# A change to a kernel

A Trainium2 kernel in raw Bass. Each change is traced through the code before it is run; then its result is given, and at the end why.

## The inputs

From the reference program:

~~~python
kernel_name = 'mk_early_fusion_d2_tok_img256_r4_1a2104'
~~~

The reference program's inputs, by name, type and shape:

~~~text
x: float32 [128, 1, 224, 224]
txt: float32 [128, 32, 64]
L0_tok_W: float32 [7, 64]
L0_tok_b: float32 [64]
L0_attn_ln_w: float32 [64]
L0_attn_ln_b: float32 [64]
L0_attn_Wu: float32 [64, 128]
L0_attn_bu: float32 [128]
L0_attn_Wv: float32 [64, 128]
L0_attn_bv: float32 [128]
L0_attn_Wbase: float32 [64, 128]
L0_attn_bbase: float32 [128]
L0_attn_q_w: float32 [1, 128]
L0_attn_q_b: float32 [1, 128]
L0_attn_k_w: float32 [1, 128]
L0_attn_k_b: float32 [1, 128]
L0_attn_w_rel: float32 [2047]
L0_attn_Wo: float32 [128, 64]
L0_attn_bo: float32 [64]
L0_ffn_hl_w: float32 [4, 16, 64]
L0_ffn_hl_b: float32 [4, 16]
L0_ffn_wq: float32 [4, 4, 16, 16]
L0_ffn_wk: float32 [4, 16, 16]
L0_ffn_wv: float32 [4, 16, 16]
L0_ffn_gate_w: float32 [4, 4, 64]
L0_ffn_gate_b: float32 [4, 4]
L0_ffn_ln_g: float32 [16]
L0_ffn_ln_b: float32 [16]
L0_ffn_fc1_w: float32 [16, 16]
L0_ffn_fc1_b: float32 [16]
L0_ffn_fc2_w: float32 [16, 16]
L0_ffn_fc2_b: float32 [16]
L0_ffn_fnorm_g: float32 [16]
L0_ffn_fnorm_b: float32 [16]
L0_ffn_fgate_w: float32 [4, 64]
L1_attn_Wk: float32 [64, 64]
L1_attn_Wv: float32 [64, 64]
L1_attn_Wr: float32 [64, 64]
L1_attn_Wo: float32 [64, 64]
L1_attn_Wk_ffn: float32 [64, 256]
L1_attn_Wv_ffn: float32 [256, 64]
L1_attn_Wr_ffn: float32 [64, 64]
L1_attn_g1: float32 [64]
L1_attn_b1: float32 [64]
L1_attn_g2: float32 [64]
L1_attn_b2: float32 [64]
L1_attn_spatial_decay: float32 [64]
L1_attn_spatial_first: float32 [64]
L1_ffn_Wr: float32 [64, 64]
L1_ffn_br: float32 [64]
L1_ffn_W1: float32 [64, 64, 128]
L1_ffn_b1: float32 [64, 128]
L1_ffn_W2: float32 [64, 128, 64]
L1_ffn_b2: float32 [64, 64]
~~~

## The kernel

This version passes the check below. Parts that the changes do not touch are left out, as marked.

~~~python
from contextlib import ExitStack
import numpy as np
import concourse.bass as bass
from concourse import mybir
F32 = mybir.dt.float32
BF16 = mybir.dt.bfloat16
U32 = mybir.dt.uint32
ALU = mybir.AluOpType
ACT = mybir.ActivationFunctionType
AX_X = mybir.AxisListType.X
ds = bass.ds
B, IMG, TXT, D = 128, 224, 32, 64
GRID = 8
NTOK = GRID * GRID + TXT
P = 128
G = 4
NG = B // G
GC = G * D
FC = (G // 2) * NTOK
# ... lines 20 to 22 left out
NX = 64
SLOT = 128
NBLK = 2 * B * NTOK // SLOT + NX
# ... lines 26 to 35 stand in the diff
    eng.wait_ge(sem, value)
def grouped(eng, n, *stages, unroll=2):
    lmax = max(lag for lag, _ in stages)
    lo = -(-(lmax + 2) // unroll) * unroll
    def step(t, first, last):
        for lag, stage in stages:
            if isinstance(t, int) and not first <= t - lag < last:
                continue
            stage(t - lag, (t - lag) % unroll)
    for t in range(lo):
        step(t, 0, n)
    with eng.Fori(lo // unroll, n // unroll) as turn:
        for u in range(unroll):
            for lag, stage in stages:
                stage(turn * unroll + (u - lag), (u - lag) % unroll)
    for t in range(n, n + lmax):
        step(t, 0, n)
class Link:
    def __init__(self, eng, sem, g, per, at=0):
        self.eng, self.sem, self.base, self.per, self.n = eng, sem, g * per + at, per - at, 0
    def __call__(self, ins):
        self.n += 1
        assert self.n <= self.per
        ins.then_inc(self.sem, 1)
        self.eng.wait_ge(self.sem, self.base + self.n)
def build(nc, t_in, out):
    ctx = ExitStack()
    with ctx:
        def sb(name, shape, dt=F32):
            return ctx.enter_context(nc.sbuf_tensor(name, shape, dt))
        def sem(name):
            return ctx.enter_context(nc.semaphore(name))
        class Arena:
            def __init__(self, tile):
                self.tile, self.at = tile, 0
            def __call__(self, name, shape):
                n = int(np.prod(shape[1:]))
                t = self.tile[0:shape[0], self.at:self.at + n]
                self.at += n
                assert self.at <= self.tile.shape[1], name
                dims = " ".join(f"d{i}" for i in range(len(shape) - 1))
                sizes = {f"d{i}": v for i, v in enumerate(shape[1:])}
                return t if len(shape) == 2 else t.rearrange(f"p ({dims}) -> p {dims}", **sizes)
        PS = ctx.enter_context(nc.psum_tensor("PS", [P, 8, 512], F32))
# ... lines 80 to 82 left out
        H = sb("H", [NTOK, B * D])
        XR = sb("XR", [P, B * D])
        ident = sb("ident", [P, P])
        loads, late_loads, zeroed = [], [], []
        def weight(name, shape, *parts):
            w = sb(name, shape)
            for where, src in parts:
                loads.append((w[where], src))
            return w
# ... lines 92 to 94 left out
        every = slice(None)
# ... lines 96 to 162 left out
        def spread(v, reps, n):
            return bass.AP(v.tensor, v.offset, [[0, reps], [1, n]])
# ... lines 165 to 177 left out
        c_g1, c_b1, c_g2, c_b2, c_w, c_u = (both("c_" + n, t_in["L1_attn_" + n]) for n in
                                            ("g1", "b1", "g2", "b2", "spatial_decay", "spatial_first"))
        c_start = tabs("c_start", [P, FC])
        c_decay = tabs("c_decay", [P, FC])
        d_wr = diagonal("d_wr", t_in["L1_ffn_Wr"])
# ... lines 183 to 192 stand in the diff
        t0, ta, tb, tc, td = (Arena(arena) for _ in range(5))
        ximg = t0("ximg", [RB, 2, G, 2, IMG])
        Y1 = XR[0:RB, :].rearrange("p (c r n) -> p c r n", c=2, r=4)
# ... lines 196 to 199 left out
        ones = sb("ones", [1, P])
        mhalf = sb("mhalf", [P, 16])
        stat = sb("stat", [P, 2, 3, 8])
        rstd = sb("rstd", [P, 2, 8])
        xc = sb("xc", [P, 2, GC])
        sq = sb("sq", [P, 2, GC])
        xn = sb("xn", [P, 2, GC])
        xF = sb("xF", [P, 2, FC])
# ... lines 208 to 272 left out
        w1 = tc("w1", [P, FC])
        w2 = tc("w2", [P, FC])
        w3 = tc("w3", [P, FC])
        w4 = tc("w4", [P, FC])
        sy = tc("sy", [P, FC])
# ... lines 278 to 308 stand in the diff
        img_in = [sem("img_in0"), sem("img_in1")]
        const_set, mask_set = sem("const_set"), sem("mask_set")
        rows_done, rows_kept = sem("rows_done"), sem("rows_kept")
        cols_done, cols_kept = sem("cols_done"), sem("cols_kept")
        wrep_done, gsel_done = sem("wrep_done"), sem("gsel_done")
        tok_done, tok_kept = sem("tok_done"), sem("tok_kept")
        tokT_done, tokT_kept = sem("tokT_done"), sem("tokT_kept")
        hank_done, rope_chain, rope_set = sem("hank_done"), sem("rope_chain"), sem("rope_set")
        ln_chain = sem("ln_chain")
        ln_var, ln_rstd, ln_xn = sem("ln_var"), sem("ln_rstd"), sem("ln_xn")
        ln_xT, ln_xF = sem("ln_xT"), sem("ln_xF")
        a_proj, a_silu = sem("a_proj"), sem("a_silu")
        a_rope, a_kpart, a_ropec = sem("a_rope"), sem("a_kpart"), sem("a_ropec")
        a_qk_done, a_kern, a_kernc = sem("a_qk_done"), sem("a_kern"), sem("a_kernc")
        a_av, a_uo, a_wo_done, a_h = sem("a_av"), sem("a_uo"), sem("a_wo_done"), sem("a_h")
        (b_sx, b_sxF, b_vs, b_vx, b_pad, b_k, b_kk, b_q, b_qk, b_s, b_max, b_sub, b_exp, b_pt, b_ptk, b_av, b_avk, b_bt, b_den, b_o, b_om, b_oT, b_oF, b_gate, b_gd, b_ge, b_gs, b_m1, b_pw1, b_r1, b_hn, b_fxT, b_fxF, b_fc1, b_h1, b_fc2, b_y, b_yT, b_pw2, b_r2, b_fo, b_foT, b_foF, b_fg, b_wd, b_we, b_h, b_chain4, b_chain5) = map(sem, (
            "b_sx b_sxF b_vs b_vx b_pad b_k b_kk b_q b_qk b_s b_max b_sub b_exp b_pt b_ptk b_av b_avk b_bt b_den b_o b_om b_oT b_oF b_gate b_gd b_ge b_gs b_m1 b_pw1 b_r1 b_hn b_fxT b_fxF b_fc1 b_h1 b_fc2 b_y b_yT b_pw2 b_r2 b_fo b_foT b_foF b_fg b_wd b_we b_h b_chain4 b_chain5").split())
        (c_kv, c_kvS, c_chain, c_arg, c_exp, c_sy, c_wod, c_x1, c_x2, c_var2, c_rstd2, c_xn2, c_xT2, c_h2F, c_ff, c_krS, c_kkS, c_r2S, c_vfd, c_fc, c_h, tab_set) = map(sem, (
# ... lines 327 to 334 stand in the diff
        block = ctx.enter_context(nc.Block())
        x_img = t_in["x"].rearrange("(g i) o (c p) w -> g p (i o c) w", i=G, c=2)
        def bank(i, parts, cols):
            return PS[0:parts, i, 0:cols]
        def hgroup(g):
            return H[:, ds(g * GC, GC)]
        def ln_sums(eng, g, u, k):
            c = ln_chain
            c0 = k * NG * 5 + g * 5
            v = hgroup(g).rearrange("p (b d) -> p b d", d=D)
            s = stat[0:NTOK, u, 0, 0:G]
            m = stat[0:NTOK, u, 1, 0:G]
            xcg, sqg = xc[0:NTOK, u, :], sq[0:NTOK, u, :]
            eng.tensor_reduce(s, v, AX_X, ALU.add).then_inc(c, 1)
            eng.wait_ge(c, c0 + 1)
            eng.tensor_scalar(m, s, -1.0 / D, None, ALU.mult).then_inc(c, 1)
            eng.wait_ge(c, c0 + 2)
            eng.tensor_tensor(xcg.rearrange("p (b d) -> p b d", d=D), v,
                              m.unsqueeze(2).broadcast_to([NTOK, G, D]), ALU.add).then_inc(c, 1)
            eng.wait_ge(c, c0 + 3)
            eng.tensor_tensor(sqg, xcg, xcg, ALU.mult).then_inc(c, 1)
            eng.wait_ge(c, c0 + 4)
            eng.tensor_reduce(s, sqg.rearrange("p (b d) -> p b d", d=D), AX_X, ALU.add).then_inc(c, 1)
            eng.wait_ge(c, c0 + 5)
        @block.sync
# ... lines 360 to 366 stand in the diff
                         t_in["txt"].rearrange("b t d -> t b d")).then_inc(txt_in, 16)
            def load_images(g, u):
                wait(sp, rows_done, g - 1)
# ... lines 370 to 393 stand in the diff
                             H[:, c * CH * D:(c + 1) * CH * D].rearrange("p (b d) -> p b d", d=D)).then_inc(out_sem, 16)
            sp.wait_ge(out_sem, 16 * (B // CH))
        @block.tensor
        def _(pe):
# ... lines 398 to 448 left out
            def a_project(g, u):
# ... lines 450 to 459 left out
                for q in range(2):
                    mm = pe.matmul(PS[0:NTOK, V_, q * 256:(q + 1) * 256], xF[:, u, q * NTOK:(q + 1) * NTOK],
                                   a_wv[:, :, :].rearrange("p k e -> p (k e)"), start=False, stop=True,
                                   skip_group_check=True)
# ... lines 464 to 494 left out
            def to_features(src, dst_bank, rows=NTOK):
                for q in range(2):
                    mm = pe.transpose(PS[:, dst_bank, q * NTOK:(q + 1) * NTOK], src[:, q * P:(q + 1) * P],
                                      ident[0:NTOK, 0:NTOK])
                return mm
# ... lines 500 to 655 left out
            def c_transpose2(g, u):
                pe.wait_ge(c_xn2, g + 1)
                wait(pe, c_h2F, g)
                to_features(xn2[:, u, :], T2).then_inc(c_xT2, 1)
# ... lines 660 to 680 left out
            grouped(pe, NG, (1, c_transpose), (3, c_transpose2), (1, c_kvr), (3, c_mix), (2, c_out), (3, c_values))
            pe.wait_ge(c_h, NG)
# ... lines 683 to 721 stand in the diff
                wait(pe, e_h, g - 1)
                for k in range(EB):
                    mm = pe.matmul(PS[:, 2 + u % 2, k * SLOT:(k + 1) * SLOT], wx[0:D + 1, u, k, 0:NHX],
                                   xT[:, u % 2, k * SLOT:(k + 1) * SLOT], start=True, stop=True)
                mm.then_inc(e_up, 1)
            def e_output(g, u):
# ... lines 728 to 736 stand in the diff
        def _(act):
            act.wait_ge(weights_in, 16 * len(loads))
# ... lines 739 to 754 left out
            for k in range(B // 8):
                act.wait_ge(tokT_done, k + 1)
                act.activation(H[0:64, k * 512:(k + 1) * 512], bank(k % 2, 64, 512), ACT.Identity).then_inc(tokT_kept, 1)
            T_, B_, S_, U_, V_ = range(5)
            def a_features(g, u):
                act.wait_ge(ln_xT, g + 1)
                wait(act, a_proj, (g - 1) * 4)
                act.activation(xF[:, u, :], bank(T_, P, FC), ACT.Identity, bias=a_lnb[:, :],
                               scale=a_lnw[:, :]).then_inc(ln_xF, 1)
            def a_silus(g, u):
                wait(act, a_rope, g - 1)
                wait(act, a_uo, g - 1)
                for k, (bk, dst, bias) in enumerate(((B_, Bs, a_bb), (S_, Bw, a_bs), (U_, U, a_bu))):
                    act.wait_ge(a_proj, g * 4 + k + 1)
                    act.activation(dst[:, u, :], bank(bk, P, G * NTOK), ACT.Silu, bias=bias[:, :]).then_inc(a_silu, 1)
# ... lines 770 to 774 left out
            def copy_out(dst, src, **kw):
                return act.activation(dst, src, ACT.Identity, **kw)
# ... lines 777 to 849 left out
            act.wait_ge(tab_set, 3)
            T_, A_, R_, OO, T2, K0, K1, ZZ = range(8)
            def c_features(g, u):
                act.wait_ge(ln_xT, 2 * NG + g + 1)
                wait(act, c_kv, g - 1)
                act.activation(xF[:, u, :], bank(T_, P, FC), ACT.Identity, bias=c_b1[:, :], scale=c_g1[:, :]).then_inc(ln_xF, 1)
# ... lines 856 to 870 left out
            def c_relu2(g, u):
# ... lines 872 to 875 left out
                act.activation(r2S[:, :], PS[0:NTOK, ZZ, 0:GC], ACT.Tanh, scale=0.5).then_inc(c_r2S, 1)
                act.wait_ge(c_krS, g + 1)
                act.activation(kk2[:, :, :], kr[:, :, :], ACT.Square).then_inc(c_kkS, 1)
            grouped(act, NG, (1, c_features), (3, c_features2), (1, c_kvs), (3, c_relu2), (2, c_exps))
            act.wait_ge(c_h, NG)
# ... lines 881 to 908 stand in the diff
            pool.memset(mhalf[:, :], -0.5).then_inc(const_set, 1)
            pool.memset(Vx[:, :, :, :].rearrange("p a b c -> p (a b c)"), 0.0).then_inc(const_set, 1)
# ... lines 911 to 919 left out
            def a_power(g, u):
                pool.wait_ge(ln_var, g + 1)
                wait(pool, ln_xn, g - 1)
                pool.tensor_tensor(rstd[0:NTOK, u, 0:G], stat[0:NTOK, u, 2, 0:G], mhalf[0:NTOK, 0:G],
                                   ALU.pow).then_inc(ln_rstd, 1)
            def a_kparts(g, u):
                pool.wait_ge(a_silu, g * 4 + 2)
                wait(pool, a_rope, g - 1)
                for dst, src, tab in ((ka, Bs, rk[0]), (kb, Bw, rk[1])):
                    pool.tensor_tensor(dst[:, u, :].rearrange("p (b t) -> p b t", b=G),
                                       src[:, u, :].rearrange("p (b t) -> p b t", b=G),
                                       tab[:, :].unsqueeze(1).broadcast_to([P, G, NTOK]), ALU.mult).then_inc(a_kpart, 1)
            grouped(pool, NG, (0, a_power), (1, a_kparts))
            pool.wait_ge(a_h, NG)
            def b_power(g, u):
                pool.wait_ge(ln_var, NG + g + 1)
                wait(pool, ln_xn, NG + g - 1)
                pool.tensor_tensor(rstd[0:NTOK, u, 0:G], stat[0:NTOK, u, 2, 0:G], mhalf[0:NTOK, 0:G],
                                   ALU.pow).then_inc(ln_rstd, 1)
# ... lines 939 to 947 left out
            def b_weigh(g, u):
                pool.wait_ge(b_gs, g + 1)
                wait(pool, b_pw1, g)
                pool.tensor_tensor(M1[:, :].rearrange("p (m d) -> p m d", d=DH),
                                   OT[:, u, :, :].rearrange("p b (m d) -> p (b m) d", d=DH),
                                   gs[:, :].unsqueeze(2).broadcast_to([NTOK, G * NM, DH]), ALU.mult).then_inc(b_m1, 1)
            def b_pow1(g, u):
                pool.wait_ge(b_pw1, g + 1)
                pool.tensor_tensor(hst[:, 3, :], hst[:, 2, :], mhalf[0:NTOK, :], ALU.pow).then_inc(b_r1, 1)
            def b_pow2(g, u):
                pool.wait_ge(b_pw2, g + 1)
                pool.tensor_tensor(hst[:, 3, :], hst[:, 2, :], mhalf[0:NTOK, :], ALU.pow).then_inc(b_r2, 1)
# ... lines 960 to 962 left out
            def c_power(g, u):
                pool.wait_ge(ln_var, 2 * NG + g + 1)
                wait(pool, ln_xn, 2 * NG + g - 1)
                pool.tensor_tensor(rstd[0:NTOK, u, :], stat[0:NTOK, u, 2, :], mhalf[0:NTOK, 0:2 * G],
                                   ALU.pow).then_inc(ln_rstd, 1)
            def c_power2(g, u):
                pool.wait_ge(c_var2, g + 1)
                wait(pool, c_xn2, g - 1)
                pool.tensor_tensor(hst2[:, u, G:2 * G], hst2[:, u, 0:G], mhalf[0:NTOK, 0:G], ALU.pow).then_inc(c_rstd2, 1)
            grouped(pool, NG, (0, c_power), (2, c_power2))
            pool.wait_ge(c_h, NG)
# ... lines 974 to 999 stand in the diff
            n = 0
            for (w, b_), (ws, bs_), (t0, t1, t2) in (((a_qk[0], a_qk[1]), (a_qks[0], a_qks[1]), rq),
# ... lines 1002 to 1019 left out
            dve.wait_ge(tokT_kept, B // 8)
            dve.wait_ge(txt_in, 16)
            K_, O_, W_ = 5, 6, 7
            def a_ln(g, u):
                wait(dve, ln_rstd, g - 1)
                ln_sums(dve, g, u, 0)
                dve.tensor_scalar(stat[0:NTOK, u, 2, 0:G], stat[0:NTOK, u, 0, 0:G], (1 + EPS5) / D,
                                  EPS5 * EPS5, ALU.mult, ALU.add).then_inc(ln_var, 1)
            def a_norm(g, u):
                dve.wait_ge(ln_rstd, g + 1)
                wait(dve, ln_xT, g - 1)
# ... lines 1031 to 1221 left out
            def rows_of(t):
                return t.rearrange("p (b d) -> p b d", d=D)
            def c_ln(g, u):
                wait(dve, ln_rstd, 2 * NG + g - 1)
                ln_sums(dve, g, u, 2)
                s_ = stat[0:NTOK, u, 0, 0:G]
# ... lines 1228 to 1249 left out
            def c_wkv2(g, u):
# ... lines 1251 to 1264 left out
                dve.tensor_tensor(sy[:, :], w3[:, :], w2[:, :], ALU.mult).then_inc(c_sy, 1)
            def c_resid(g, u):
# ... lines 1267 to 1272 left out
                s_, m_ = hst2[:, u, 0:G], hst2[:, u, G:2 * G]
# ... lines 1274 to 1280 left out
                dve.tensor_scalar(s_, s_, 1.0 / D, EPS5, ALU.mult, ALU.add).then_inc(c_var2, 1)
            def c_norm2(g, u):
                dve.wait_ge(c_rstd2, g + 1)
                wait(dve, c_xT2, g - 1)
                dve.tensor_tensor(rows_of(xn2[:, u, :]), rows_of(hc2[:, u, :]),
                                  hst2[:, u, G:2 * G].unsqueeze(2).broadcast_to([NTOK, G, D]), ALU.mult).then_inc(c_xn2, 1)
            def c_end(g, u):
                dve.wait_ge(c_vfd, g + 1)
                link = Link(dve, c_fc, g, 3)
                link(dve.scalar_tensor_tensor(fT2[:, :], r2S[:, :], 1.0, PS[0:NTOK, ZZ, GC:2 * GC], ALU.add, ALU.mult))
                link(dve.scalar_tensor_tensor(fT2[:, :], fT2[:, :], 0.5, X2[:, u, :], ALU.mult, ALU.add))
                link(dve.tensor_tensor(hgroup(g), hgroup(g), fT2[:, :], ALU.add))
# ... lines 1293 to 1374 stand in the diff
                link(dve.tensor_tensor(rows_of(Y2g[:, t]), rows_of(Y2g[:, t]), gate[1], ALU.mult))
                link(dve.tensor_tensor(XR[0:NTOK, t], XR[0:NTOK, t], Y2g[:, t], ALU.add))
                dve.tensor_tensor(H[:, t], H[:, t], XR[0:NTOK, t], ALU.add).then_inc(d_comb, 1)
# ... lines 1378 to 1382 left out
def _constants():
# ... lines 1384 to 1396 left out
        sel[m, r, c] = 1
    half = E_ATT // 2
    inv = (10000.0 ** (-np.arange(half, dtype=np.float32) / np.float32(half))).astype(np.float32)
# ... lines 1400 to 1405 stand in the diff
    }
def kernel(**inputs):
# ... lines 1408 to 1410 left out
    arrays, t_in = {}, {}
# ... lines 1412 to 1414 left out
              "t_fc2_w": ("L0_ffn_fc2_w", (1, 0), (DH, DH)), "t_gate_w": ("L0_ffn_gate_w", (0, 2, 1), (NH, NE * DH, NE))}
    for name, (source, axes, shape) in turned.items():
        inputs[name] = np.ascontiguousarray(np.transpose(inputs[source], axes)).reshape(shape)
# ... lines 1418 to 1425 stand in the diff
        arrays[f"in_{name}_dram"] = a
        t_in[name] = nc.dram_tensor(f"in_{name}_dram", a.shape, mybir.dt.from_np(a.dtype), kind="ExternalInput").ap()
    out = nc.dram_tensor("out_0_dram", (B, NTOK, D), F32, kind="ExternalOutput").ap()
# ... lines 1429 to 1431 left out
~~~

## The check

Each version is built for the chip and then run in the instruction-level simulator with its race detector on. The run must end, and the outputs must be finite and agree with the reference within bounds. A version can fail by a data race, a semaphore race, a deadlock, NaN or inf, wrong values, a read of memory that it has not written, or a refusal by the build. The simulator fills memory that was never written with NaN and refuses most reads of bytes that still belong to an earlier tile.

## Change 1, to the kernel above

~~~diff
--- before.py
+++ after.py
@@ -26,10 +26,15 @@
 NHX = 128
 EB = 4
 CH = B // 4
+GD = 8
+NR = B // GD
+GDC = GD * D
+ROW = D + 1
+TRASH = 2 * B * NTOK
 NU = G * NH
 E_ATT = 128
 EPS5, EPS8 = 1e-5, 1e-8
-C_LINKS, D_LINKS = 14, 12
+C_LINKS = 14
 def wait(eng, sem, value):
     if isinstance(value, int) and value <= 0:
         return
@@ -183,10 +188,12 @@
         d_br = weight("d_br", [1, G, NX],
                       *[((every, b, every), t_in["L1_ffn_br"].rearrange("(o e) -> o e", o=1)) for b in range(G)])
         d_tri = weight("d_tri", [NTOK, NTOK], ((every, every), t_in["c_tri"][0:NTOK, 0:NTOK]))
-        d_trix = weight("d_trix", [NX, NX], ((every, every), t_in["c_tri"][0:NX, 0:NX]))
-        d_iota = weight("d_iota", [NTOK, NBLK], ((every, every), spread(t_in["c_iota"], NTOK, NBLK)))
+        d_iota = weight("d_iota", [P, NX], ((every, every), spread(t_in["c_iota"], P, NX)))
+        d_step = weight("d_step", [P, 9], ((every, every), t_in["c_step"]))
+        d_tokf = weight("d_tokf", [NTOK, B * 2], ((every, every), t_in["c_tok"]))
+        d_tok = sb("d_tok", [NTOK, NR, GD, 2], U32)
         d_trib = sb("d_trib", [NTOK, NTOK], BF16)
-        d_oneb = sb("d_oneb", [NTOK, 1], BF16)
+        d_oneb = sb("d_oneb", [NTOK, P], BF16)
         onesq = sb("onesq", [P, P])
         cmask = tabs("cmask", [NTOK, NE, NTOK // 2]).bitcast(BF16)
         identb = tabs("identb", [NTOK, NTOK // 2]).bitcast(BF16)
@@ -278,31 +285,43 @@
         fT = tc("fT", [NTOK, GC])
         def bf(name, n):
             return td(name, [NTOK, n // 2]).bitcast(BF16)
-        OH1, OH2, OHs = (bf(n, B * NX) for n in ("OH1", "OH2", "OHs"))
-        OD = td("OD", [NTOK, B * NX])
-        Lg = sb("Lg", [NTOK, 2, G, NX])
-        m8 = sb("m8", [NTOK, 2, G, 8])
-        i8 = sb("i8", [NTOK, 2, G, 8], U32)
+        OH = [bf(f"OH{u}", 2 * GD * NX) for u in range(2)]
+        OHs = [bf(f"OHs{u}", GD * NX) for u in range(2)]
+        dxc = td("dxc", [NTOK, 2, GDC])
+        dsq = td("dsq", [NTOK, GDC])
+        dxn = td("dxn", [NTOK, 2, GDC])
+        dxF = td("dxF", [P, 2, 2 * FC])
+        dst = td("dst", [NTOK, 2, 4, GD])
+        Lg = td("Lg", [NTOK, 2, GD, NX])
+        m8 = td("m8", [NTOK, 2, GD, 8])
+        i8 = td("i8", [NTOK, 2, GD, 8]).bitcast(U32)
+        TI = td("TI", [NTOK, 2, 2, GD])
+        slx = td("slx", [NTOK, GDC])
+        slg = td("slg", [NTOK, GDC])
+        slp = td("slp", [NTOK, 2, GDC])
+        TS_ = td("TS_", [NTOK, 2 * GD])
+        cc, cap, off = (td(n, [P, 2, NX]) for n in ("cc", "cap", "off"))
+        fill, offn, dif, capx, ccx = (td(n, [P, NX]) for n in ("fill", "offn", "dif", "capx", "ccx"))
+        over = td("over", [P, NX, 7])
+        nb = td("nb", [P, 2, NX + 1])
+        tab1, tab2, tabx = (td(n, [P, 2, NX]) for n in ("tab1", "tab2", "tabx"))
+        bex = td("bex", [P, 2])
+        SLu = sb("SLu", [NTOK, 2, 2, GD], U32)
         TV = sb("TV", [NTOK, 2, B])
-        TI = sb("TI", [NTOK, 2, B])
-        TS_ = sb("TS_", [NTOK, 2, B])
-        SLu = sb("SLu", [NTOK, 2, B], U32)
-        cnt = sb("cnt", [NX, 3, B])
-        cs = sb("cs", [NX, 8])
-        cmp = sb("cmp", [NX, NBLK])
-        blk = sb("blk", [1, NBLK])
         blku = sb("blku", [1, NBLK], U32)
+        XG = Arena(XR)("XG", [NTOK, 2, GD, 2, ROW])
         te = Arena(arena)
-        xb = te("xb", [P, 4, EB, D])
-        wx = te("wx", [P, 4, EB, NHX + D])
+        xb = te("xb", [P, 4, EB, ROW])
+        wx = te("wx", [P, 4, EB, NHX + 2 * D])
         xT = te("xT", [D + 1, 2, EB * SLOT])
         hT = te("hT", [P, 2, EB * SLOT])
         yb = te("yb", [P, 2, EB, D])
         Y2g = te("Y2g", [NTOK, B * D])
-        zt = sb("zt", [P, 1024])
+        zt = sb("zt", [P, 16, ROW])
+        ztf = sb("ztf", [P, 16])
         wpack = t_in["t_experts"]
-        XD = nc.dram_tensor("routed_rows", (NBLK * SLOT, D), F32, kind="Internal").ap()
-        YD = nc.dram_tensor("expert_rows", (NBLK * SLOT, D), F32, kind="Internal").ap()
+        XD = nc.dram_tensor("routed_rows", (NBLK * SLOT, ROW), F32, kind="Internal").ap()
+        YD = nc.dram_tensor("expert_rows", (TRASH + P, D), F32, kind="Internal").ap()
         weights_in = sem("weights_in")
         late_in, zeros_set = sem("late_in"), sem("zeros_set")
         txt_in = sem("txt_in")
@@ -327,8 +346,9 @@
             "c_kv c_kvS c_chain c_arg c_exp c_sy c_wod c_x1 c_x2 c_var2 c_rstd2 c_xn2 c_xT2 c_h2F c_ff c_krS c_kkS c_r2S c_vfd c_fc c_h tab_set").split())
         c_tab = sem("c_tab")
         out_sem = sem("out_sem")
-        (d_xr, d_lg, d_lgS, d_m8, d_i8, d_top, d_chain, d_diff, d_exp, d_oh, d_cnt, d_nblk, d_base, d_off, d_rank, d_rankS, d_slots, d_cmp, d_blkp, d_blk, zeros_out, scat, e_ones, e_xT, e_xTs, e_up, e_h, e_down, e_y, e_go, d_go, d_sum, d_comb) = map(sem, (
-            "d_xr d_lg d_lgS d_m8 d_i8 d_top d_chain d_diff d_exp d_oh d_cnt d_nblk d_base d_off d_rank d_rankS d_slots d_cmp d_blkp d_blk zeros_out scat e_ones e_xT e_xTs e_up e_h e_down e_y e_go d_go d_sum d_comb").split())
+        (d_lg, d_lgS, d_m8, d_i8, d_top, d_ohs, d_rank, d_book, d_cell, d_slots, d_rows, d_tokc, d_exp, d_diff, d_fin, d_blkp, d_blk, zt_set, zeros_out, e_ones, e_xT, e_xTs, e_up, e_h, e_down, e_y, e_go, d_comb) = map(sem, (
+            "d_lg d_lgS d_m8 d_i8 d_top d_ohs d_rank d_book d_cell d_slots d_rows d_tokc d_exp d_diff d_fin d_blkp d_blk zt_set zeros_out e_ones e_xT e_xTs e_up e_h e_down e_y e_go d_comb").split())
+        scat = [sem(f"scat{u}") for u in range(2)]
         e_in = [sem(f"e_in{u}") for u in range(4)]
         e_st = [sem(f"e_st{u}") for u in range(2)]
         gath = [sem(f"gath{c}") for c in range(4)]
@@ -360,7 +380,7 @@
         def _(sp):
             for dst, src in loads:
                 sp.dma_start(dst, src).then_inc(weights_in, 16)
-            sp.wait_ge(zeros_set, len(zeroed) + 1)
+            sp.wait_ge(zeros_set, len(zeroed))
             for dst, src in late_loads:
                 sp.dma_start(dst, src).then_inc(late_in, 16)
             sp.dma_start(H[GRID * GRID:NTOK, :].rearrange("p (b d) -> p b d", d=D),
@@ -370,24 +390,28 @@
                 sp.dma_start(ximg[:, u, :, :, :].rearrange("p i c w -> p (i c) w"),
                              x_img[ds(g, 1)].rearrange("o p n w -> p (o n) w")).then_inc(img_in[u], 16)
             grouped(sp, NG, (0, load_images))
-            sp.wait_ge(zeros_set, len(zeroed) + 1)
-            xd = XD.rearrange("(n p r) d -> n p (r d)", p=P, r=1024 // D)
+            sp.wait_ge(zt_set, 3)
+            xd = XD.rearrange("(n p r) d -> n p (r d)", p=P, r=16)
             for n in range(xd.shape[0]):
-                sp.dma_start(xd[n], zt[:, :]).then_inc(zeros_out, 16)
+                sp.dma_start(xd[n], zt[:, :, :].rearrange("p r d -> p (r d)")).then_inc(zeros_out, 16)
             def load_blocks(g, u):
-                wait(sp, e_down, g - 3)
+                wait(sp, e_st[u % 2], (g - 2 - u % 2) * 32)
                 sp.dma_start(xb[:, u, :, :], XD[ds(g * (EB * SLOT), EB * SLOT)].rearrange("(k p) d -> p k d", p=P)
                              ).then_inc(e_in[u], 16)
                 for k in range(EB):
                     e = sp.value_load(blku[0:1, ds(g * EB + k, 1)], min_val=0, max_val=NX - 1)
                     sp.dma_start(wx[:, u, k, :], wpack[ds(e, 1)].rearrange("o p w -> p (o w)")).then_inc(e_in[u], 16)
-            def store_blocks(g, u):
-                sp.wait_ge(e_y, g + 1)
-                sp.dma_start(YD[ds(g * (EB * SLOT), EB * SLOT)].rearrange("(k p) d -> p k d", p=P),
-                             yb[:, u % 2, :, :]).then_inc(e_st[u % 2], 16)
-            sp.wait_ge(scat, 16 * 2 * B)
+            for u in range(2):
+                sp.wait_ge(scat[u], 16 * B)
             sp.wait_ge(d_blk, 1)
-            grouped(sp, NBLK // EB, (0, load_blocks), (3, store_blocks), unroll=4)
+            grouped(sp, NBLK // EB, (0, load_blocks), unroll=4)
+            for st in e_st:
+                sp.wait_ge(st, 16 * NBLK // 2)
+            yd = YD[0:TRASH, :].rearrange("(k t b) d -> k t (b d)", k=2, t=NTOK)
+            for c in range(B // CH):
+                for k, dst in enumerate((XR, Y2g)):
+                    sp.dma_start(dst[0:NTOK, c * CH * D:(c + 1) * CH * D],
+                                 yd[k, :, c * CH * D:(c + 1) * CH * D]).then_inc(gath[c], 16)
             for c in range(B // CH):
                 sp.wait_ge(d_comb, c + 1)
                 sp.dma_start(out[c * CH:(c + 1) * CH].rearrange("b t d -> t b d"),
@@ -683,39 +707,43 @@
             def d_transpose(g, u):
                 pe.wait_ge(ln_xn, 3 * NG + g + 1)
                 wait(pe, ln_xF, 3 * NG + g)
-                to_features(xn[0:NTOK, u, :], 0).then_inc(ln_xT, 1)
+                for q in range(4):
+                    mm = pe.transpose(PS[:, 0, q * NTOK:(q + 1) * NTOK], dxn[:, u, q * P:(q + 1) * P], ident[0:NTOK, 0:NTOK])
+                mm.then_inc(ln_xT, 1)
             def d_logits(g, u):
                 pe.wait_ge(ln_xF, 3 * NG + g + 1)
                 wait(pe, d_lgS, g)
-                pe.matmul(bank(1, NTOK, G * NX), ones[:, 0:NTOK], d_br[:, :, :].rearrange("p b e -> p (b e)"),
+                pe.matmul(bank(1, NTOK, GD * NX), ones[:, 0:NTOK],
+                          d_br[:, :, :].rearrange("p b e -> p (b e)").unsqueeze(1).broadcast_to([1, GD // G, G * NX]),
                           start=True, stop=True)
-                for q in range(2):
-                    mm = pe.matmul(PS[0:NTOK, 1, q * 2 * NX:(q + 1) * 2 * NX], xF[:, u, q * NTOK:(q + 1) * NTOK],
+                for q in range(4):
+                    mm = pe.matmul(PS[0:NTOK, 1, q * 2 * NX:(q + 1) * 2 * NX], dxF[:, u, q * NTOK:(q + 1) * NTOK],
                                    flat(d_wr), start=False, stop=True, skip_group_check=True)
                 mm.then_inc(d_lg, 1)
-            grouped(pe, NG, (1, d_transpose), (1, d_logits))
-            pe.wait_ge(d_oh, 3)
-            for b in range(B):
-                mm = pe.matmul(PS[0:NX, 2, b:b + 1], OHs[:, b * NX:(b + 1) * NX], d_oneb[:, :], start=True, stop=True)
-            mm.then_inc(d_cnt, 1)
-            pe.wait_ge(d_nblk, 1)
-            pe.matmul(PS[0:NX, 3, 0:1], d_trix[:, :], cs[:, 0:1], start=True, stop=True).then_inc(d_base, 1)
-            pe.wait_ge(d_cmp, 1)
-            pe.matmul(PS[0:1, 3, 0:NBLK], onesq[0:NX, 0:1], cmp[:, :], start=True, stop=True).then_inc(d_blkp, 1)
-            pe.wait_ge(d_off, 1)
             def d_ranks(g, u):
-                wait(pe, d_rankS, g - 1)
-                pe.matmul(bank(4 + u, NTOK, 512), onesq[0:NX, 0:NTOK], OD[0:NX, ds(g * 512, 512)], start=True, stop=False)
-                pe.matmul(bank(4 + u, NTOK, 512), d_trib[:, :], OHs[:, ds(g * 512, 512)], start=False,
-                          stop=True).then_inc(d_rank, 1)
-            grouped(pe, B // 8, (0, d_ranks))
+                pe.wait_ge(d_ohs, g + 1)
+                wait(pe, d_slots, g - 1)
+                pe.matmul(bank(2 + u, NTOK, GD * NX), d_trib[:, :], OHs[u][:, :], start=True, stop=True)
+                for b in range(1, GD):
+                    pe.matmul(PS[0:NTOK, 2 + u, b * NX:GD * NX], d_oneb[:, 0:NTOK], OHs[u][:, 0:(GD - b) * NX],
+                              start=False, stop=True, skip_group_check=True)
+                for b in range(GD):
+                    mm = pe.matmul(bank(4 + u, P, NX), d_oneb[:, :], OHs[u][:, b * NX:(b + 1) * NX],
+                                   start=(b == 0), stop=(b == GD - 1))
+                mm.then_inc(d_rank, 1)
+            pe.wait_ge(tab_set, 5)
+            grouped(pe, NR, (1, d_transpose), (1, d_logits), (1, d_ranks))
+            pe.wait_ge(d_fin, 1)
+            for h in range(2):
+                mm = pe.matmul(PS[0:1, 6, h * P:(h + 1) * P], bex[:, h:h + 1], ident[:, :], start=True, stop=True)
+            mm.then_inc(d_blkp, 1)
             pe.wait_ge(e_ones, 2)
             def e_transpose(g, u):
                 pe.wait_ge(e_in[u], (g - u) * (4 * (1 + EB)) + 16 * (1 + EB))
                 wait(pe, e_xTs, g - 1)
                 pe.sem_inc(e_go, 1)
                 for k in range(EB):
-                    mm = pe.transpose(PS[0:D, u % 2, k * SLOT:(k + 1) * SLOT], xb[:, u, k, :], ident[:, :])
+                    mm = pe.transpose(PS[0:D, u % 2, k * SLOT:(k + 1) * SLOT], xb[:, u, k, 0:D], ident[:, :])
                 mm.then_inc(e_xT, 1)
             def e_hidden(g, u):
                 pe.wait_ge(e_xTs, g + 1)
@@ -728,9 +756,8 @@
                 pe.wait_ge(e_h, g + 1)
                 wait(pe, e_y, g - 1)
                 for k in range(EB):
-                    o = PS[:, 4 + u % 2, k * D:(k + 1) * D]
-                    pe.matmul(o, hT[:, u % 2, k * SLOT:(k + 1) * SLOT], wx[:, u, k, NHX:NHX + D], start=True, stop=False)
-                    mm = pe.matmul(o, onesq[96:97, :], wx[96:97, u, k, 0:D], start=False, stop=True)
+                    mm = pe.matmul(PS[:, 4 + u % 2, k * D:(k + 1) * D], hT[:, u % 2, k * SLOT:(k + 1) * SLOT],
+                                   wx[:, u, k, NHX:NHX + D], start=True, stop=True)
                 mm.then_inc(e_down, 1)
             grouped(pe, NBLK // EB, (0, e_transpose), (2, e_output), (1, e_hidden), unroll=4)
         @block.scalar
@@ -881,28 +908,32 @@
             def d_features(g, u):
                 act.wait_ge(ln_xT, 3 * NG + g + 1)
                 wait(act, d_lg, g - 1)
-                copy_out(xF[:, u, :], bank(0, P, FC)).then_inc(ln_xF, 1)
+                copy_out(dxF[:, u, :], bank(0, P, 2 * FC)).then_inc(ln_xF, 1)
+            def d_keep(g, u):
+                act.wait_ge(ln_xn, 3 * NG + g + 1)
+                wait(act, scat[u], (g - u) * (8 * 2 * GD))
+                copy_out(XG[:, u, :, :, 0:D], dxn[:, u, :].rearrange("p (b d) -> p b d", d=D).unsqueeze(2)
+                         .broadcast_to([NTOK, GD, 2, D])).then_inc(d_rows, 1)
             def d_logitsS(g, u):
                 act.wait_ge(d_lg, g + 1)
-                wait(act, d_i8, (g - 1) * G)
-                copy_out(Lg[:, u, :, :], bank(1, NTOK, G * NX).rearrange("p (b e) -> p b e", b=G)).then_inc(d_lgS, 1)
-            grouped(act, NG, (1, d_features), (1, d_logitsS))
+                wait(act, d_i8, (g - 1) * GD)
+                copy_out(Lg[:, u, :, :], bank(1, NTOK, GD * NX).rearrange("p (b e) -> p b e", b=GD)).then_inc(d_lgS, 1)
+            grouped(act, NR, (1, d_features), (1, d_logitsS), (1, d_keep))
             act.wait_ge(d_diff, 1)
             act.activation(TV[:, 1, :], TV[:, 1, :], ACT.Exp).then_inc(d_exp, 1)
             def e_rows(g, u):
                 act.wait_ge(e_xT, g + 1)
                 wait(act, e_up, g - 1)
                 copy_out(xT[0:D, u % 2, :], bank(u % 2, D, EB * SLOT)).then_inc(e_xTs, 1)
-            def e_out(g, u):
-                act.wait_ge(e_down, g + 1)
-                wait(act, e_st[u % 2], (g - u % 2) * 8)
-                copy_out(yb[:, u % 2, :, :], bank(4 + u % 2, P, EB * D).rearrange("p (k d) -> p k d", k=EB)).then_inc(e_y, 1)
-            grouped(act, NBLK // EB, (0, e_rows), (2, e_out), unroll=4)
+            grouped(act, NBLK // EB, (0, e_rows), unroll=4)
         @block.gpsimd
         def _(pool):
             for tile in zeroed:
                 pool.memset(tile[:], 0.0).then_inc(zeros_set, 1)
-            pool.memset(zt[:, :], 0.0).then_inc(zeros_set, 1)
+            pool.memset(zt[:, :, :].rearrange("p r d -> p (r d)"), 0.0).then_inc(zt_set, 1)
+            pool.memset(ztf[:, :], float(TRASH)).then_inc(zt_set, 1)
+            pool.wait_ge(zt_set, 2)
+            pool.tensor_copy(zt.bitcast(U32)[:, :, D], ztf[:, :]).then_inc(zt_set, 1)
             pool.memset(onesq[:, :], 1.0).then_inc(const_set, 1)
             pool.memset(d_oneb[:, :], 1.0).then_inc(const_set, 1)
             pool.memset(ones[:, :], 1.0).then_inc(const_set, 1)
@@ -974,26 +1005,27 @@
             def d_power(g, u):
                 pool.wait_ge(ln_var, 3 * NG + g + 1)
                 wait(pool, ln_xn, 3 * NG + g - 1)
-                pool.tensor_tensor(rstd[0:NTOK, u, 0:G], stat[0:NTOK, u, 2, 0:G], mhalf[0:NTOK, 0:G],
-                                   ALU.pow).then_inc(ln_rstd, 1)
-            def d_keep(g, u):
-                pool.wait_ge(ln_xn, 3 * NG + g + 1)
-                pool.tensor_copy(XR[0:NTOK, ds(g * GC, GC)], xn[0:NTOK, u, :]).then_inc(d_xr, 1)
-            grouped(pool, NG, (0, d_power), (1, d_keep))
-            pool.wait_ge(zeros_out, 16 * (NBLK * SLOT * D // (P * 1024)))
-            pool.wait_ge(d_slots, 1)
-            pool.wait_ge(d_xr, NG)
-            for b in range(B):
-                for k in range(2):
-                    pool.indirect_dma_start(XD, bass.IndirectOffsetOnAxis(SLu[:, k, b:b + 1], 0),
-                                            XR[0:NTOK, b * D:(b + 1) * D], None).then_inc(scat, 16)
-            pool.wait_ge(scat, 16 * 2 * B)
-            for st in e_st:
-                pool.wait_ge(st, 16 * (NBLK // EB // 2))
-            for b in range(B):
-                for k, dst in enumerate((XR, Y2g)):
-                    pool.indirect_dma_start(dst[0:NTOK, b * D:(b + 1) * D], None, YD,
-                                            bass.IndirectOffsetOnAxis(SLu[:, k, b:b + 1], 0)).then_inc(gath[b // CH], 16)
+                pool.tensor_tensor(dst[:, u, 3, :], dst[:, u, 2, :], mhalf[0:NTOK, 0:GD], ALU.pow).then_inc(ln_rstd, 1)
+            def d_label(g, u):
+                wait(pool, scat[u], (g - u) * (8 * 2 * GD))
+                pool.tensor_copy(XG.bitcast(U32)[:, u, :, :, D], d_tok[:, ds(g, 1), :, :].rearrange("p o b k -> p (o b) k")).then_inc(d_tokc, 1)
+            def d_scatter(g, u):
+                pool.wait_ge(d_slots, g + 1)
+                pool.wait_ge(d_rows, g + 1)
+                pool.wait_ge(d_tokc, g + 1)
+                for b in range(GD):
+                    for k in range(2):
+                        pool.indirect_dma_start(XD, bass.IndirectOffsetOnAxis(SLu[:, u, k, b:b + 1], 0),
+                                                XG[:, u, b, k, :], None).then_inc(scat[u], 16)
+            pool.wait_ge(zeros_out, 16 * (NBLK // 16))
+            pool.wait_ge(tab_set, 4)
+            grouped(pool, NR, (0, d_power), (1, d_label), (2, d_scatter))
+            def e_back(g, u):
+                pool.wait_ge(e_y, g + 1)
+                for k in range(EB):
+                    pool.indirect_dma_start(YD, bass.IndirectOffsetOnAxis(xb.bitcast(U32)[:, u, k, D:D + 1], 0),
+                                            yb[:, u % 2, k, :], None).then_inc(e_st[u % 2], 16)
+            grouped(pool, NBLK // EB, (2, e_back), unroll=4)
         @block.vector
         def _(dve):
             dve.wait_ge(weights_in, 16 * len(loads))
@@ -1293,82 +1325,114 @@
                 dve.sem_inc(c_h, 1)
             grouped(dve, NG, (2, c_wkv1), (0, c_ln), (2, c_wkv2), (3, c_end), (2, c_resid), (0, c_norm), (2, c_norm2))
             dve.wait_ge(c_h, NG)
-            def d_ln(g, u):
+            link = Link(dve, tab_set, 0, 5, 3)
+            link(dve.tensor_copy(d_tok[:, :, :, :].rearrange("p r b k -> p (r b k)"), d_tokf[:, :]))
+            link(dve.tensor_copy(d_trib[:, :], d_tri[:, :]))
+            link = Link(dve, c_tab, 0, 10, 5)
+            for t in (cc, cap, off, tabx):
+                link(dve.memset(t[:, :, :].rearrange("p a e -> p (a e)"), 0.0))
+            link(dve.memset(nb[:, :, :].rearrange("p a e -> p (a e)"), 0.0))
+            def sums_of(t):
+                return t.rearrange("p (b d) -> p b d", d=D)
+            def d_sums(g, u):
                 wait(dve, ln_rstd, 3 * NG + g - 1)
-                ln_sums(dve, g, u, 3)
-                dve.tensor_scalar(stat[0:NTOK, u, 2, 0:G], stat[0:NTOK, u, 0, 0:G], 1.0 / D, EPS5,
-                                  ALU.mult, ALU.add).then_inc(ln_var, 1)
+                link = Link(dve, ln_chain, g, 5)
+                link.base += 3 * NG * 5
+                v, s_, m_ = sums_of(H[:, ds(g * GDC, GDC)]), dst[:, u, 0, :], dst[:, u, 1, :]
+                link(dve.tensor_reduce(s_, v, AX_X, ALU.add))
+                link(dve.tensor_scalar(m_, s_, -1.0 / D, None, ALU.mult))
+                link(dve.tensor_tensor(sums_of(dxc[:, u, :]), v, m_.unsqueeze(2).broadcast_to([NTOK, GD, D]), ALU.add))
+                link(dve.tensor_tensor(dsq[:, :], dxc[:, u, :], dxc[:, u, :], ALU.mult))
+                link(dve.tensor_reduce(s_, sums_of(dsq[:, :]), AX_X, ALU.add))
+                dve.tensor_scalar(dst[:, u, 2, :], s_, 1.0 / D, EPS5, ALU.mult, ALU.add).then_inc(ln_var, 1)
             def d_norm(g, u):
                 dve.wait_ge(ln_rstd, 3 * NG + g + 1)
                 wait(dve, ln_xT, 3 * NG + g - 1)
-                wait(dve, d_xr, g - 1)
-                dve.tensor_tensor(rows_of(xn[0:NTOK, u, :]), rows_of(xc[0:NTOK, u, :]),
-                                  rstd[0:NTOK, u, 0:G].unsqueeze(2).broadcast_to([NTOK, G, D]), ALU.mult).then_inc(ln_xn, 1)
+                wait(dve, d_rows, g - 1)
+                dve.tensor_tensor(sums_of(dxn[:, u, :]), sums_of(dxc[:, u, :]),
+                                  dst[:, u, 3, :].unsqueeze(2).broadcast_to([NTOK, GD, D]), ALU.mult).then_inc(ln_xn, 1)
             def d_best(g, u):
                 dve.wait_ge(d_lgS, g + 1)
-                dve.sem_inc(d_go, 1)
-                for b in range(G):
+                for b in range(GD):
                     dve.max(out=m8[:, u, b, :], in_=Lg[:, u, b, :]).then_inc(d_m8, 1)
-                dve.wait_ge(d_m8, g * G + G)
-                dve.sem_inc(d_go, 1)
-                for b in range(G):
+                dve.wait_ge(d_m8, g * GD + GD)
+                for b in range(GD):
                     dve.max_index(out=i8[:, u, b, :], in_max=m8[:, u, b, :], in_values=Lg[:, u, b, :]).then_inc(d_i8, 1)
-                dve.tensor_copy(TV[:, :, ds(g * G, G)], m8[:, u, :, 0:2].rearrange("p b k -> p k b")).then_inc(d_top, 1)
-                dve.wait_ge(d_i8, g * G + G)
-                dve.tensor_copy(TI[:, :, ds(g * G, G)], i8[:, u, :, 0:2].rearrange("p b k -> p k b")).then_inc(d_top, 1)
-            grouped(dve, NG, (2, d_best), (0, d_ln), (0, d_norm))
-            dve.wait_ge(d_top, 2 * NG)
-            dve.tensor_copy(d_trib[:, :], d_tri[:, :]).then_inc(d_oh, 1)
+                dve.tensor_copy(TV[:, :, ds(g * GD, GD)], m8[:, u, :, 0:2].rearrange("p b k -> p k b"))
+                dve.wait_ge(d_i8, g * GD + GD)
+                dve.tensor_copy(TI[:, u, :, :], i8[:, u, :, 0:2].rearrange("p b k -> p k b")).then_inc(d_top, 1)
+                dve.wait_ge(d_top, g * 2 + 1)
+                wait(dve, d_rank, g - 1)
+                dve.tensor_tensor(OH[u][:, :].rearrange("p (m e) -> p m e", e=NX),
+                                  TI[:, u, :, :].rearrange("p k b -> p (k b)").unsqueeze(2).broadcast_to([NTOK, 2 * GD, NX]),
+                                  d_iota[0:NTOK, :].unsqueeze(1).broadcast_to([NTOK, 2 * GD, NX]), ALU.is_equal).then_inc(d_top, 1)
+                dve.wait_ge(d_top, g * 2 + 2)
+                dve.tensor_tensor(OHs[u][:, :], OH[u][:, 0:GD * NX], OH[u][:, GD * NX:2 * GD * NX], ALU.add).then_inc(d_ohs, 1)
+            def d_places(g, u):
+                n = 1 - u
+                dve.wait_ge(d_rank, g + 1)
+                dve.tensor_tensor(capx[:, :], cap[:, u, :], off[:, u, :], ALU.add)
+                dve.tensor_tensor(ccx[:, :], cc[:, u, :], off[:, u, :], ALU.add)
+                link = Link(dve, d_book, g, 13, 0)
+                link(dve.tensor_tensor(cc[:, n, :], cc[:, u, :], bank(4 + u, P, NX), ALU.add))
+                link(dve.tensor_tensor(fill[:, :], cc[:, n, :], cap[:, u, :], ALU.subtract))
+                link(dve.tensor_tensor(over[:, :, :], fill[:, :].unsqueeze(2).broadcast_to([P, NX, 7]),
+                                       d_step[:, 2:9].unsqueeze(1).broadcast_to([P, NX, 7]), ALU.is_gt))
+                link(dve.tensor_copy(nb[:, 0, 0:1], nb[:, 1, NX:NX + 1]))
+                link(dve.tensor_reduce(nb[:, 0, 1:NX + 1], over[:, :, :], AX_X, ALU.add))
+                link(dve.tensor_tensor_scan(nb[:, 1, :], onesq[:, 0:NX + 1], nb[:, 0, :], 0.0, ALU.mult, ALU.add))
+                dve.scalar_tensor_tensor(cap[:, n, :], nb[:, 0, 1:NX + 1], float(SLOT), cap[:, u, :], ALU.mult, ALU.add)
+                link(dve.scalar_tensor_tensor(offn[:, :], nb[:, 1, 0:NX], float(SLOT), cap[:, u, :], ALU.mult, ALU.subtract))
+                link(dve.tensor_tensor(dif[:, :], offn[:, :], off[:, u, :], ALU.subtract))
+                x, y = slx[:, :].rearrange("p (b e) -> p b e", e=NX), slg[:, :].rearrange("p (b e) -> p b e", e=NX)
+                def each(t):
+                    return t[0:NTOK, :].unsqueeze(1).broadcast_to([NTOK, GD, NX])
+                link(dve.tensor_tensor(x, bank(2 + u, NTOK, GD * NX).rearrange("p (b e) -> p b e", e=NX), each(ccx), ALU.add))
+                link(dve.tensor_tensor(y, x, each(capx), ALU.is_ge))
+                link(dve.tensor_tensor(y, y, each(dif), ALU.mult))
+                link(dve.tensor_tensor(x, x, y, ALU.add))
+                dve.tensor_tensor(slp[:, :, :], slx[:, :].unsqueeze(1).broadcast_to([NTOK, 2, GDC]),
+                                  OH[u][:, :].rearrange("p (k m) -> p k m", k=2), ALU.mult).then_inc(d_cell, 1)
+                dve.scalar_tensor_tensor(fill[:, :], nb[:, 0, 1:NX + 1], 0.0, dif[:, :], ALU.is_gt, ALU.mult)
+                j = d_step[:, 0:2].unsqueeze(2).broadcast_to([P, 2, NX])
+                dve.tensor_tensor(tab1[:, :, :], nb[:, 1, 0:NX].unsqueeze(1).broadcast_to([P, 2, NX]), j, ALU.is_le)
+                dve.tensor_tensor(tab2[:, :, :], nb[:, 1, 1:NX + 1].unsqueeze(1).broadcast_to([P, 2, NX]), j, ALU.is_le).then_inc(d_cell, 1)
+                dve.wait_ge(d_cell, g * 4 + 2)
+                dve.tensor_reduce(TS_[:, :], slp[:, :, :].rearrange("p k (b e) -> p (k b) e", e=NX), AX_X, ALU.add)
+                dve.tensor_tensor(off[:, n, :], off[:, u, :], fill[:, :], ALU.add)
+                dve.tensor_tensor(tab1[:, :, :], tab1[:, :, :], tab2[:, :, :], ALU.subtract).then_inc(d_cell, 1)
+                dve.wait_ge(d_cell, g * 4 + 3)
+                wait(dve, scat[u], (g - u) * (8 * 2 * GD))
+                dve.tensor_copy(SLu[:, u, :, :].rearrange("p k b -> p (k b)"), TS_[:, :]).then_inc(d_slots, 1)
+                dve.tensor_tensor(tabx[:, :, :], tabx[:, :, :], tab1[:, :, :], ALU.add).then_inc(d_cell, 1)
+                dve.wait_ge(d_cell, g * 4 + 4)
+            grouped(dve, NR, (1, d_norm), (2, d_places), (0, d_sums), (1, d_best))
             dve.tensor_tensor(TV[:, 1, :], TV[:, 1, :], TV[:, 0, :], ALU.subtract).then_inc(d_diff, 1)
-            def seq(t):
-                return t.rearrange("p (b e) -> p b e", e=NX)
-            iota = d_iota[:, 0:NX].unsqueeze(1).broadcast_to([NTOK, B, NX])
-            link = Link(dve, d_chain, 0, D_LINKS)
-            for k, oh in enumerate((OH1, OH2)):
-                link(dve.tensor_tensor(seq(oh[:, :]), TI[:, k, :].unsqueeze(2).broadcast_to([NTOK, B, NX]), iota, ALU.is_equal))
-            dve.tensor_tensor(OHs[:, :], OH1[:, :], OH2[:, :], ALU.add).then_inc(d_oh, 2)
+            link = Link(dve, d_top, 0, 2 * NR + 4, 2 * NR)
+            link(dve.tensor_tensor(tab1[:, :, :], tabx[:, :, :], d_iota[:, :].unsqueeze(1).broadcast_to([P, 2, NX]), ALU.mult))
+            dve.tensor_reduce(bex[:, :], tab1[:, :, :], AX_X, ALU.add).then_inc(d_fin, 1)
             dve.wait_ge(d_exp, 1)
             link(dve.tensor_scalar(TV[:, 0, :], TV[:, 1, :], 1.0, None, ALU.add))
             link(dve.reciprocal(TV[:, 0, :], TV[:, 0, :]))
             link(dve.tensor_tensor(TV[:, 1, :], TV[:, 1, :], TV[:, 0, :], ALU.mult))
-            dve.wait_ge(d_cnt, 1)
-            link(dve.tensor_tensor_scan(cnt[:, 0, :], onesq[0:NX, 0:B], PS[0:NX, 2, 0:B], 0.0, ALU.mult, ALU.add))
-            link(dve.tensor_tensor(cnt[:, 1, :], cnt[:, 0, :], PS[0:NX, 2, 0:B], ALU.subtract))
-            link(dve.tensor_scalar(cmp[:, :], d_iota[0:NX, :], float(SLOT), cnt[:, 0, B - 1:B], ALU.mult, ALU.is_lt))
-            dve.tensor_reduce(cs[:, 0:1], cmp[:, :], AX_X, ALU.add).then_inc(d_nblk, 1)
-            dve.wait_ge(d_base, 1)
-            link(dve.tensor_scalar(cs[:, 2:3], PS[0:NX, 3, 0:1], float(SLOT), None, ALU.mult))
-            link(dve.tensor_tensor(cs[:, 3:4], PS[0:NX, 3, 0:1], cs[:, 0:1], ALU.add))
-            dve.tensor_scalar(cmp[:, :], d_iota[0:NX, :], cs[:, 3:4], None, ALU.is_ge).then_inc(d_cmp, 1)
-            link(dve.tensor_scalar(cnt[:, 2, :], cnt[:, 1, :], cs[:, 2:3], None, ALU.add))
-            dve.tensor_tensor(seq(OD[0:NX, :]), cnt[:, 2, :].unsqueeze(2).broadcast_to([NX, B, NX]),
-                              ident[0:NX, 0:NX].unsqueeze(1).broadcast_to([NX, B, NX]), ALU.mult).then_inc(d_off, 1)
             dve.wait_ge(d_blkp, 1)
-            link(dve.tensor_scalar(blk[:, :], PS[0:1, 3, 0:NBLK], float(NX - 1), None, ALU.min))
-            dve.tensor_copy(blku[:, :], blk[:, :]).then_inc(d_blk, 1)
-            def d_slot(g, u):
-                dve.wait_ge(d_rank, g + 1)
-                link = Link(dve, d_chain, g, 4)
-                link.base = D_LINKS + g * 4
-                for k, oh in enumerate((OH1, OH2)):
-                    pr = (xc, sq)[k][0:NTOK, :, :].rearrange("p a b -> p (a b)")
-                    ins = dve.tensor_tensor(pr, bank(4 + u, NTOK, 512), oh[:, ds(g * 512, 512)], ALU.mult)
-                    link(ins)
-                    ins = dve.tensor_reduce(TS_[:, k, ds(g * 8, 8)], seq(pr), AX_X, ALU.add)
-                    link(ins)
-                dve.sem_inc(d_rankS, 1)
-            grouped(dve, B // 8, (0, d_slot))
-            dve.tensor_copy(SLu[:, :, :], TS_[:, :, :]).then_inc(d_slots, 1)
+            dve.tensor_copy(blku[:, :], PS[0:1, 6, 0:NBLK]).then_inc(d_blk, 1)
+            dve.wait_ge(d_rows, NR)
             dve.memset(xT[D:D + 1, 0, :], 1.0).then_inc(e_ones, 1)
             dve.memset(xT[D:D + 1, 1, :], 1.0).then_inc(e_ones, 1)
             def e_relu(g, u):
                 dve.wait_ge(e_up, g + 1)
                 wait(dve, e_down, g - 1)
                 dve.tensor_scalar(hT[:, u % 2, :], bank(2 + u % 2, P, EB * SLOT), 0.0, None, ALU.max).then_inc(e_h, 1)
-            grouped(dve, NBLK // EB, (1, e_relu), unroll=4)
-            link = Link(dve, d_sum, 0, 2 * (B // CH))
+            def e_out(g, u):
+                dve.wait_ge(e_down, g + 1)
+                wait(dve, e_st[u % 2], (g - u % 2) * 32)
+                dve.tensor_tensor(yb[:, u % 2, :, :], PS[:, 4 + u % 2, 0:EB * D].rearrange("p (k d) -> p k d", k=EB),
+                                  wx[:, u, :, NHX + D:NHX + 2 * D], ALU.add).then_inc(e_y, 1)
+            grouped(dve, NBLK // EB, (1, e_relu), (2, e_out), unroll=4)
+            link = Link(dve, c_tab, 0, 10 + 2 * (B // CH), 10)
             for c in range(B // CH):
-                dve.wait_ge(gath[c], 16 * 2 * CH)
+                dve.wait_ge(gath[c], 16 * 2)
                 t = slice(c * CH * D, (c + 1) * CH * D)
                 gate = [TV[:, k, c * CH:(c + 1) * CH].unsqueeze(2).broadcast_to([NTOK, CH, D]) for k in range(2)]
                 dve.tensor_tensor(rows_of(XR[0:NTOK, t]), rows_of(XR[0:NTOK, t]), gate[0], ALU.mult)
@@ -1400,6 +1464,8 @@
     ang = np.arange(NTOK, dtype=np.float32)[None, :] * inv[:, None]
     return {
         "c_tri": np.triu(np.ones((P, P)), 1), "c_iota": np.arange(NBLK),
+        "c_step": np.concatenate([np.arange(NBLK).reshape(2, P).T, np.tile(SLOT * np.arange(7), (P, 1))], axis=1),
+        "c_tok": (np.arange(NTOK)[:, None, None] * B + np.arange(B)[None, :, None] + B * NTOK * np.arange(2)).reshape(NTOK, 2 * B),
         "c_ident": np.eye(P), "c_antid": np.eye(NTOK)[::-1], "c_filt": filt.T, "c_sel": sel.reshape(7, P),
         "c_jmask": (np.arange(P)[:, None] % GRID == np.arange(GRID)[None, :]),
         "c_cos": np.concatenate([np.cos(ang)] * 2), "c_sin": np.concatenate([-np.sin(ang), np.sin(ang)]),
@@ -1418,8 +1484,8 @@
     for source in {v[0] for v in turned.values()}:
         del inputs[source]
     w1, b1, w2, b2 = (inputs.pop("L1_ffn_" + n) for n in ("W1", "b1", "W2", "b2"))
-    pack = np.zeros((NX, P, NHX + D), np.float32)
-    pack[:, 0:D, 0:NHX], pack[:, D, 0:NHX], pack[:, 96, 0:D], pack[:, :, NHX:] = w1, b1, b2, w2
+    pack = np.zeros((NX, P, NHX + 2 * D), np.float32)
+    pack[:, 0:D, 0:NHX], pack[:, D, 0:NHX], pack[:, :, NHX:NHX + D], pack[:, :, NHX + D:] = w1, b1, w2, b2[:, None, :]
     inputs["t_experts"] = pack
     for name, a in list(inputs.items()) + [(k, np.ascontiguousarray(v, dtype=np.float32)) for k, v in _constants().items()]:
         a = np.ascontiguousarray(a)
~~~

### Trace

**1. The diff, hunk by hunk.**
- Constants: GD=8, NR=16, GDC=512, ROW=65, TRASH=24576; `D_LINKS` goes.
- Weights: `d_iota` [P,64], `d_step` [P,9], `d_tokf`, `d_tok` U32; `d_oneb` [96,128]; `d_trix` goes.
- Tiles: new `td` tiles (`OH`, `OHs`, `dxc`, `dst`, `cc`, `cap`, `off`, `nb`, `tab*`); `XG` over `XR`; `xb`, `wx`, `zt` reshaped; `XD`, `YD` resized.
- Semaphores: `d_book`, `d_cell`, `d_rows`, `d_tokc`, `d_fin`, `zt_set`, `scat[2]` and others.
- SP: zero fill, block loads, final plain loads of `YD`.
- PE: `d_transpose`, `d_logits`, `d_ranks` (banks 2–5), table transpose (bank 6), `e_output`.
- ACT: `d_features`, `d_keep`, `d_logitsS`; `e_out` leaves.
- Pool: `zt` set-up, `d_label`, `d_scatter`, `e_back`.
- DVE: `d_sums`, `d_norm`, `d_best`, `d_places`, tail, `e_out`.
- Host: `c_step`, `c_tok`, wider pack.

**2. Arena space.** The old `td` set held three tiles of 4096 words and `OD` of 8192, so 20480 words. The new `td` set adds to about 10000 words. The new `te` set is 1040+4096+1024+1024+512+8192=15888 words. Both are under the old 20480, which the passing `assert self.at <= self.tile.shape[1]` admitted.

**3. Zero fill.** `XD` has 256·128=32768 rows, and `xd` has 32768/(128·16)=16 pieces. Pool waits `16 * (NBLK // 16)`=256, which matches. `zt_set` gets memset, memset, copy, making 3; the copy follows `pool.wait_ge(zt_set, 2)`, and SP waits 3. `zeros_set` now counts only `zeroed`, as its remaining printed wait does.

**4. Extended counters.** `Link(dve, tab_set, 0, 5, 3)` starts at 3 and makes 4 (`d_tok`) and 5 (`d_trib`); Pool waits 4 and PE waits 5. `Link(dve, c_tab, 0, 10, 5)` has per=5 with four memsets and one `nb` memset, so five. The last `c_tab` link starts at 10 with eight slots and two per chunk over four chunks. The earlier five increments of `c_tab` lie in lines left out.

**5. Schedule of the routing loop.** `grouped(dve, NR, (1, d_norm), (2, d_places), (0, d_sums), (1, d_best))` has lmax=2, so lo=4. Turns t=0..3 are written out, `Fori(2, 8)` covers 4..15, and t=16, 17 drain.
- t=0: `d_sums(0)`.
- t=1: `d_norm(0)`, `d_sums(1)`, `d_best(0)`.
- t=2: `d_norm(1)`, `d_places(0)`, `d_sums(2)`, `d_best(1)`.
- t=3: `d_norm(2)`, `d_places(1)`, `d_sums(3)`, `d_best(2)`.

Does `d_norm(0)` wait on something later? It needs `ln_rstd` 3·NG+1, given by `d_power(0)` on Pool after `ln_var` from `d_sums(0)`. No cycle there.

**6. Counts in `d_sums` and `d_best`.** `d_sums` links five instructions with per=5 and base g·5+3·NG·5; the sixth increments `ln_var`. Five match five. `d_best` adds 8 to `d_m8` and 8 to `d_i8`, waited at g·8+8. `d_top` gets 2 per group and is waited at 2g+1 and 2g+2. These agree for g=0, g=7 and g=15.

**7. Feeding `d_places`.** `d_ranks(0)` waits `d_ohs` 1, which `d_best(0)` gives at t=1, and then increments `d_rank`. `d_places(0)` waits `d_rank` 1. For g=1, `d_ranks(1)` needs `d_ohs` 2 (`d_best(1)`, t=2) and `wait(pe, d_slots, 0)`, which is skipped. Entry to `d_places(1)` is therefore reachable.

**8. Does the `d_book` count match its constant?** The line is `link = Link(dve, d_book, g, 13, 0)`, with `self.base = g * per + at`, hence 13g. The linked instructions in the body are:
1. `cc[:, n, :]`
2. `fill` subtract
3. `over` is_gt
4. `nb` tensor_copy
5. `nb` tensor_reduce
6. tensor_tensor_scan
7. `offn`
8. `dif`
9. `x` from the bank plus `each(ccx)`
10. `y` is_ge
11. `y` times `each(dif)`
12. `x` plus `y`

`capx` and `ccx` precede the link and are plain. The write of `cap[:, n, :]` is a plain `dve.scalar_tensor_tensor`. The `slp` product increments `d_cell`. So there are 12 increments per call and not 13.

**9. Does the shortfall bite?** `Link.__call__` asserts only `self.n <= self.per`, and 12 ≤ 13 raises nothing. In g=0 the waits are 1..12 and are met; `d_book` ends at 12. In g=1, base=13: the first link adds 1, giving 13, and then waits for 14. The only other occurrence of `d_book` in the diff is its name in the semaphore list; the name is new, so no unchanged line can increment it. The next increment is behind that wait on the same DVE stream. The wait is never met, at t=3, in straight code before `Fori`.

**10. Could `d_cell` have a like gap?** Its increments are `slp`, `tab2`, the `tab1` difference and `tabx`: four, waited at 4g+2, 4g+3, 4g+4. That one agrees.

**11. Other places.** The book-keeping is sound: `over` tests fill > 128·j for j=0..6, and at most 768 rows per expert per group need 6 new blocks; total blocks stay ≤192+64=256. The arena hand-over waits on `scat` and `d_blk`, with `d_blk` behind `d_fin` and `d_blkp`. In `e_back`, unused rows of several blocks all name row 24576 of `YD` without waits between the DMAs. The Trainium skill says a row repeated within one DMA keeps one writer's data and that the same engine or queue does not order two DMAs. That row is not in `YD[0:TRASH, :]`, but it is an unordered write pair. It lies after the routing loop, which never ends.

**12. A build hazard.** `zt.bitcast(U32)` is called on the tile rather than a slice; the printed lines do not decide whether that form is accepted, so it carries no verdict.

**13. Weighing.** The `d_book` mismatch is certain on every schedule and is met in the second group of sixteen. The `YD` collision could only appear later. The forecast is a hang: DVE stops for ever at `d_book` ≥ 14 with the value 13, and PE, Pool, ACT and SP then starve behind it.

Verdict before the run: it deadlocks (chance of passing: 3 in 100).

### Result

The version deadlocked.

~~~text
DeadlockException: Deadlock detected!
simulate(): machine quiescent with 17 timeline(s) still parked — deadlock:
  core 0 I-11639: parked on SemWait { wait: SyncWait { sync_type: semaphore, id: 219, ant_name: Some("d_book"), wait_mode: sem_ge_imm, wait_value: Some(14), wait_reg: None }, receive_overhead_ns: 7 }
  core 0 I-259: parked on SemWait { wait: SyncWait { sync_type: semaphore, id: 240, ant_name: Some("scat0"), wait_mode: sem_ge_imm, wait_value: Some(2048), wait_reg: None }, receive_overhead_ns: 0 }
  core 0 I-5050: parked on SemWait { wait: SyncWait { sync_type: semaphore, id: 217, ant_name: Some("d_ohs"), wait_mode: sem_ge_imm, wait_value: Some(3), wait_reg: None }, receive_overhead_ns: 12 }
[cut]
~~~

## Why change 1 failed

Another version passed the same check. Against the failing version (the hunks that bear on the fault; 4 others are left out):

~~~diff
--- before.py
+++ after.py
@@ -1022,9 +1023,11 @@
             grouped(pool, NR, (0, d_power), (1, d_label), (2, d_scatter))
             def e_back(g, u):
                 pool.wait_ge(e_y, g + 1)
+                pool.sem_inc(go, 1)
                 for k in range(EB):
                     pool.indirect_dma_start(YD, bass.IndirectOffsetOnAxis(xb.bitcast(U32)[:, u, k, D:D + 1], 0),
-                                            yb[:, u % 2, k, :], None).then_inc(e_st[u % 2], 16)
+                                            yb[:, u % 2, k, :], None, bounds_check=TRASH - 1,
+                                            oob_is_err=False).then_inc(e_st[u % 2], 16)
             grouped(pool, NBLK // EB, (2, e_back), unroll=4)
         @block.vector
         def _(dve):
@@ -1373,7 +1378,7 @@
                 dve.wait_ge(d_rank, g + 1)
                 dve.tensor_tensor(capx[:, :], cap[:, u, :], off[:, u, :], ALU.add)
                 dve.tensor_tensor(ccx[:, :], cc[:, u, :], off[:, u, :], ALU.add)
-                link = Link(dve, d_book, g, 13, 0)
+                link = Link(dve, d_book, g, 12)
                 link(dve.tensor_tensor(cc[:, n, :], cc[:, u, :], bank(4 + u, P, NX), ALU.add))
                 link(dve.tensor_tensor(fill[:, :], cc[:, n, :], cap[:, u, :], ALU.subtract))
                 link(dve.tensor_tensor(over[:, :, :], fill[:, :].unsqueeze(2).broadcast_to([P, NX, 7]),
~~~

`link = Link(dve, d_book, g, 13, 0)` gives `base = g * per + at`, that is 13g, but `d_places` passes only twelve instructions through `link`. The write of `cap[:, n, :]` is plain and the `slp` product increments `d_cell`.

In group 0 the waits are 1 to 12, all met, and `d_book` ends at 12. In group 1 the first linked add raises it to 13 and then waits for 14: the reported I-11639, `d_book`, `wait_value: Some(14)`. The next increment stands behind that wait on the same engine, and no other line increments `d_book`. `assert self.n <= self.per` passes 12 against 13, so the build says nothing.

The other parked waits fit: `d_best(2)` comes after `d_places(1)`, so `d_ohs` stays at 2 and `d_ranks(2)` waits for 3; `scat0` cannot reach 16 * 128 = 2048.

The repair `Link(dve, d_book, g, 12)` makes the base 12g, a cure. The deciding rule is in the code: a base that advances by `per` needs exactly `per` increments per group. A chip would hang as well, since the count cannot rise; the Trainium skill's page on debugging hangs lists unsatisfiable semaphore waits as a cause (not run).

The trace in hindsight. Steps 8 and 9 decided it: twelve links against 13, value 13, wait 14, exactly as reported. The counts of steps 2, 3, 5, 6 and 10 stand on recounting.

Step 11's second fault, unordered writes to row 24576 of `YD`, was not reached. The passing version drops those writes by `bounds_check=TRASH - 1` with `oob_is_err=False`, so it does not have that collision; whether the checker would have reported it is not run.

The result shows the build accepted the program, which settles step 12's doubt about `zt.bitcast(U32)` being built. Step 4 left the earlier five `c_tab` increments to left-out lines; the DVE passed the `c_tab` waits for 6 to 10 before it stopped in `d_places(1)`, so at least five came earlier.

To carry over. When a change adds a per-group chain whose semaphore base is the group index times a constant, count the increments in the body and require equality: an assertion of "at most" misses a constant that is too large, and the hang starts in the second group.
